# A change to a kernel

A Trainium2 kernel in raw Bass. Each change is traced through the code before it is run; then its result is given, and at the end why.

## The inputs

From the reference program:

~~~python
kernel_name = 'mk_perceiver_d1_seqx_r8_0be8db'
~~~

The reference program's inputs, by name, type and shape:

~~~text
x: float32 [1, 64, 512]
ctx_4096: float32 [1, 6272, 512]
L0_xattn_Wq: float32 [512, 4096]
L0_xattn_bq: float32 [4096]
L0_xattn_Wkv: float32 [512, 2048]
L0_xattn_bkv: float32 [2048]
L0_xattn_Wo: float32 [4096, 512]
L0_xattn_bo: float32 [512]
L0_attn_codes_attn: int32 [4, 512, 512]
L0_attn_scales_attn: float32 [4, 512, 8]
L0_attn_codes_gu: int32 [2, 1792, 512]
L0_attn_scales_gu: float32 [2, 1792, 8]
L0_attn_codes_down: int32 [512, 1792]
L0_attn_scales_down: float32 [512, 28]
L0_attn_lora_A_h: float32 [6, 16, 512]
L0_attn_lora_A_down: float32 [16, 1792]
L0_attn_lora_B_attn: float32 [4, 512, 16]
L0_attn_lora_B_gu: float32 [2, 1792, 16]
L0_attn_lora_B_down: float32 [512, 16]
L0_ffn_W_base: float32 [512, 512]
L0_ffn_b_base: float32 [512]
L0_ffn_enc0: float32 [32, 512]
L0_ffn_enc1: float32 [8, 512]
L0_ffn_coefs0: float32 [3, 512, 32]
L0_ffn_coefs1: float32 [3, 512, 8]
L0_ffn_mask0: bool [3, 512, 32]
L0_ffn_mask1: bool [3, 512, 8]
~~~

## The kernel

This version passes the check below. Parts that the changes do not touch are left out, as marked.

~~~python
from contextlib import ExitStack
import numpy as np
import concourse.bass as bass
from concourse import mybir
ALU = mybir.AluOpType
ACT = mybir.ActivationFunctionType
AX_X = mybir.AxisListType.X
F32 = mybir.dt.float32
F32R = mybir.dt.float32r
I32 = mybir.dt.int32
U16 = mybir.dt.uint16
U8 = mybir.dt.uint8
P = 128
HID = 512
KT = HID // P
TOK = 64
KEYS = 6272
D = 128
NKV = 8
G = 4
NH = NKV * G
ROWS = G * TOK
RT = ROWS // P
CT = 7
CHUNK = CT * P
NCH = KEYS // CHUNK
HALF = CHUNK // 2
SCALE = float(1.0 / np.sqrt(D))
FFN = 1792
FT = FFN // P
RANK = 16
R0, R1, NEXP = 32, 8, 3
RR = R0 + R1
QBLK = 64
NF4 = [-1.0, -0.6961928009986877, -0.5250730514526367, -0.39491748809814453, -0.28444138169288635,
       -0.18477343022823334, -0.09105003625154495, 0.0, 0.07958029955625534, 0.16093020141124725,
       0.24611230194568634, 0.33791524171829224, 0.44070982933044434, 0.5626170039176941,
       0.7229568362236023, 1.0]
TW = 512
ATT_TILES = 4 * KT
GU_COLS = 2 * FFN // TW
GU_TILES = KT * GU_COLS
NT = ATT_TILES + GU_TILES + FT
EXTRA = NT - NCH * NKV
PIECE = CHUNK // 4
PIECES = KT * (CHUNK // PIECE)
PAIR_PIECES = (5, 5, 5, 1)
EPS = 1e-5
HIGHEST = 3.0e38
def split_matmuls(nc, out, hi, lo, rhi, rlo, start=True, stop=True):
    nc.tensor.matmul(out, hi, rhi, start=start, stop=False)
    nc.tensor.matmul(out, hi, rlo, start=False, stop=False)
    return nc.tensor.matmul(out, lo, rhi, start=False, stop=stop)
def wait_apart(eng, sem, value, passed):
    eng.wait_ge(sem, value)
    eng.sem_inc(passed, 1)
def perceiver_block(nc, x, ctx_t, wq, bq, wkv, bk, bv, wo, bo, codes, scales, lora_a, lora_a_down, lora_b,
                    lora_b_down, w_base, b_base, enc, coefs, mask, fourier, ident_in, out):
    with ExitStack() as top:
        def sem(name):
            return top.enter_context(nc.semaphore(name))
        def sb(stack, name, shape, dt):
            return stack.enter_context(nc.sbuf_tensor(name, shape, dt))
        def psum(stack, name, shape):
            return stack.enter_context(nc.psum_tensor(name, shape, F32))
        weights = nc.dram_tensor("expanded_weights", [NT - EXTRA, P, TW], F32).ap()
        four_dram = nc.dram_tensor("folded_fourier", [RR, HID], F32).ap()
# ... lines 68 to 87 left out
def prologue(nc, ctx_t, x, wq, bq, wkv, bk, bv, coefs, mask, fourier, ident_in, ident, acc, denom, mins, bv_sb,
             bk_sb, four_dram, wkv_hi, wkv_lo, q_hi, q_lo, ctx_hi, ctx_lo, sem, sb, psum):
    STAGES = 3
    WQ_SLOTS = 4
    NG = NH // 8
    CTX_LOADS = KT // 2
    with ExitStack() as st:
# ... lines 95 to 121 left out
        def staged(n):
            slot = n % STAGES
            if n < KT:
                return wkv[:, n], stage[:, slot], wkv_hi[:, n], wkv_lo[:, n]
            k = 2 * (n - KT)
            place = stage[:, slot, 0:2 * CHUNK].rearrange("p (k c) -> p k c", k=2)
            return ctx_t[0, k:k + 2].rearrange("k p c -> p k c"), place, ctx_hi[:, k:k + 2], ctx_lo[:, k:k + 2]
        LOADS = KT + CTX_LOADS
# ... lines 130 to 147 left out
            def load(n):
                src, place, _, _ = staged(n)
                act.dma_start(place, src).then_inc(stage_in[n % STAGES], 16)
# ... lines 151 to 179 left out
        def _(dve):
# ... lines 181 to 194 left out
            def split_stage(n):
                _, place, hi, lo = staged(n)
                dve.wait_ge(stage_rounded, n + 1)
                nc.vector.tensor_tensor(lo, place, hi.bitcast(F32), ALU.subtract).then_inc(stage_split, 1)
            def finish_queries(g):
                dve.wait_ge(q_psum, 2 * g + 2)
                heads = q_f[:, g % 2].rearrange("p (h t) -> p h t", h=8)
                nc.vector.tensor_tensor(heads, p_q[:, g % 2].rearrange("p (h t) -> p h t", h=8),
                                        bq_sb[:, 8 * g:8 * g + 8].unsqueeze(2).broadcast_to([P, 8, TOK]),
                                        ALU.add).then_inc(q_biased, 1)
                dve.wait_ge(q_biased, g + 1)
                two = slice(2 * g, 2 * g + 2)
# ... lines 207 to 210 left out
            for n in range(LOADS):
# ... lines 212 to 214 left out
                if n == 0:
                    dve.wait_ge(folded, 1)
                    nc.vector.tensor_scalar(w_four[:], p_w[:], 0.5, None, ALU.mult).then_inc(folded_out, 1)
            finish_queries(NG - 1)
        @block.tensor
# ... lines 220 to 241 left out
def attention(nc, ctx_t, codes, scales, weights, ident, acc, denom, mins, bk_sb,
              wkv_hi, wkv_lo, q_hi, q_lo, even_hi, even_lo, sem, sb, psum):
    with ExitStack() as st:
# ... lines 245 to 252 left out
        pt_hi = sb(st, "pt_hi", [P, CT, ROWS], F32R)
        pt_lo = sb(st, "pt_lo", [P, CT, ROWS], F32R)
        o_t = sb(st, "o_t", [P, ROWS], F32)
        small = sb(st, "drop_and_bases", [P, 2 * RT], F32)
        drop, high_base = small[:, 0:RT], small[:, RT:2 * RT]
        alpha = sb(st, "alpha", [P, 4, RT], F32)
        rowsum = sb(st, "rowsum", [P, 4, RT], F32)
        scale = sb(st, "scale", [P, TW], F32)
        code = sb(st, "code", [P, TW], I32)
        bit0 = sb(st, "bit0", [P, TW], U16)
        bit1 = sb(st, "bit1", [P, TW], U16)
        bit2 = sb(st, "bit2", [P, TW], U16)
        bit3 = sb(st, "bit3", [P, TW], U16)
        code16 = sb(st, "code16", [P, TW], U16)
        leaf = sb(st, "leaf", [P, 5, TW], F32)
        p_kv = psum(st, "p_kv", [P, 2, 512])
        p_s = psum(st, "p_s", [P, 2, 512])
        p_t = psum(st, "p_t", [P, 2, 512])
# ... lines 271 to 277 left out
        pt_psum, pt_rounded, pt_split = sem("pt_psum"), sem("pt_rounded"), sem("pt_split")
        o_psum, o_out, ot_psum, ot_added = sem("o_psum"), sem("o_out"), sem("ot_psum"), sem("ot_added")
        code_in, scale_in = sem("code_in"), sem("scale_in")
        code_narrow, bit0_ready, bits_ready = sem("code_narrow"), sem("bit0_ready"), sem("bits_ready")
        low_ready, high_act, high_pool = sem("low_ready"), sem("high_act"), sem("high_pool")
        low_chosen, choice, chosen = sem("low_chosen"), sem("choice"), sem("chosen")
        scaled, weight_out, bases = sem("scaled"), sem("weight_out"), sem("bases")
        pool_passed, dve_passed = sem("pool_passed"), sem("dve_passed")
        NB = NCH * NKV
        KV_USES = CT + 4
        def v_use(s, h, t):
            return 2 + KV_USES * (4 * s + h // 2) + t
        def k_use(s, h, c):
            return 2 + KV_USES * (4 * s + h // 2) + CT + 2 * (h % 2) + c
        def v_bank(h, t):
            return (h // 2 + t) % 2
        def k_bank(h, c):
            return (h // 2 + 1 + c) % 2
        block = st.enter_context(nc.Block())
        @block.sync
        def _(sp):
            def load_ctx(s, piece, first=False):
                if not first:
                    sp.wait_ge(ctx_split, PIECES * (s - 1) + piece)
                k, q = piece // 4, piece % 4
                sp.dma_start(ctx_st[:], ctx_t[s, k, :, q * PIECE:(q + 1) * PIECE]).then_inc(ctx_in, 16)
            def codes_of(n, first=False):
                if not first:
                    sp.wait_ge(code_narrow, n)
                sp.dma_start(code[:], codes[n]).then_inc(code_in, 16)
            def scales_of(n, first=False):
                if not first:
                    sp.wait_ge(scaled, n)
                for b in range(2):
                    sp.dma_start(scale[b * QBLK:(b + 1) * QBLK, :],
                                 scales[n, b].partition_broadcast(QBLK)).then_inc(scale_in, 16)
            def tile_out(n):
                sp.wait_ge(scaled, n + 1)
                sp.dma_start(weights[n], leaf[:, 4, :]).then_inc(weight_out, 16)
            codes_of(0, True)
            scales_of(0, True)
            codes_of(1)
            def chunk(s, last):
                piece = 0
                for pair in range(NKV // 2):
                    n = NKV * s + 2 * pair
                    start = isinstance(n, int) and n == 0
                    def load(q):
                        if not last and q < PAIR_PIECES[pair]:
                            load_ctx(s + 1, piece + q, start and q == 0)
                    more = not (last and pair == NKV // 2 - 1)
                    load(0)
                    if more:
                        codes_of(n + 2)
                    load(1)
                    tile_out(n)
                    scales_of(n + 1)
                    load(2)
                    if more:
                        codes_of(n + 3)
                    load(3)
                    tile_out(n + 1)
                    if more:
                        scales_of(n + 2)
                    load(4)
                    piece += PAIR_PIECES[pair]
# ... lines 344 to 346 left out
            chunk(NCH - 1, True)
            sp.wait_ge(weight_out, 16 * NB)
        @block.gpsimd
        def _(pool):
            def split_ctx(s, piece, half):
                n, k = PIECES * (s - 1) + piece, piece // 4
                keys = slice(piece % 4 * PIECE, (piece % 4 + 1) * PIECE)
                wait_apart(pool, ctx_rounded, n + 1, pool_passed)
                nc.gpsimd.tensor_tensor(ctx_lo[half][:, k, keys], ctx_st[:], ctx_hi[half][:, k, keys].bitcast(F32),
                                        ALU.subtract).then_inc(ctx_split, 1)
            def narrow(n, first=False):
                wait_apart(pool, code_in, 16 * (n + 1), pool_passed)
                if not first:
                    wait_apart(pool, bits_ready, n, pool_passed)
                nc.gpsimd.tensor_copy(code16[:], code[:]).then_inc(code_narrow, 1)
            def leaf_of(j, slot):
                return nc.gpsimd.tensor_scalar(leaf[:, slot, :], bit0[:], NF4[2 * j + 1] - NF4[2 * j], NF4[2 * j],
                                               ALU.mult, ALU.add)
            def low_leaves(n):
                wait_apart(pool, bit0_ready, n + 1, pool_passed)
                if not (isinstance(n, int) and n == 0):
                    wait_apart(pool, scaled, n, pool_passed)
                for j in range(3):
                    leaf_of(j, j)
                leaf_of(3, 3).then_inc(low_ready, 1)
            def high_leaves(n):
                wait_apart(pool, low_chosen, n + 1, pool_passed)
                leaf_of(6, 3)
                if not (isinstance(n, int) and n == 0):
                    wait_apart(pool, weight_out, 16 * n, pool_passed)
                leaf_of(7, 4).then_inc(high_pool, 1)
            def apply_scales(n):
                wait_apart(pool, scale_in, 32 * (n + 1), pool_passed)
                wait_apart(pool, chosen, n + 1, pool_passed)
                nc.gpsimd.tensor_tensor(leaf[:, 4, :], leaf[:, 0, :], scale[:], ALU.mult).then_inc(scaled, 1)
            def add_rowsum(i, h):
                wait_apart(pool, alpha_ready, i + 1, pool_passed)
                nc.gpsimd.tensor_tensor(denom[:, h, :], denom[:, h, :], alpha[:, h % 4, :], ALU.mult).then_inc(
                    denom_scaled, 1)
                wait_apart(pool, denom_scaled, i + 1, pool_passed)
                wait_apart(pool, exp_ready, 2 * i + 2, pool_passed)
                nc.gpsimd.tensor_tensor(denom[:, h, :], denom[:, h, :], rowsum[:, h % 4, :], ALU.add)
            for j in range(2):
                m = nc.gpsimd.memset(high_base[:, j:j + 1], NF4[8 + 2 * j])
            m.then_inc(bases, 1)
            narrow(0, True)
            def chunk(s, par, last):
                piece = 0
                for pair in range(NKV // 2):
                    n = NKV * s + 2 * pair
                    def split(q):
                        if not last and q < PAIR_PIECES[pair]:
                            split_ctx(s + 1, piece + q, 1 - par)
                    low_leaves(n)
                    narrow(n + 1)
                    split(0)
                    high_leaves(n)
                    add_rowsum(n, 2 * pair)
                    apply_scales(n)
                    low_leaves(n + 1)
                    split(1)
                    if not (last and pair == NKV // 2 - 1):
                        narrow(n + 2)
                    split(2)
                    high_leaves(n + 1)
                    add_rowsum(n + 1, 2 * pair + 1)
                    split(3)
                    apply_scales(n + 1)
                    split(4)
                    piece += PAIR_PIECES[pair]
            chunk(0, 0, False)
# ... lines 418 to 424 left out
            def project_keys(bank, half, h, c, k):
                cols = slice(h * D, (h + 1) * D)
                keys = slice(c * HALF, (c + 1) * HALF)
                m = split_matmuls(nc, p_kv[:, bank, 0:HALF], wkv_hi[:, k, cols], wkv_lo[:, k, cols],
                                  ctx_hi[half][:, k, keys], ctx_lo[half][:, k, keys],
                                  start=(k == 0), stop=(k == KT - 1))
                if k == KT - 1:
                    m.then_inc(kv_psum, 1)
            def static_first(i):
                return isinstance(i, int) and i == 0
            def turn_output(i):
                pe.wait_ge(o_out, i + 1)
                if not static_first(i):
                    pe.wait_ge(ot_added, i)
                for r in range(RT):
                    m = nc.tensor.transpose(p_ot[:, r * D:(r + 1) * D], o_t[:, r * P:(r + 1) * P], ident[:])
                m.then_inc(ot_psum, 1)
            def turn_probs(i, c, skip):
                if c == 0:
                    pe.wait_ge(exp_ready, 2 * i + 2)
                if not skip:
                    pe.wait_ge(pt_split, 4 * i + c - 1)
                for t in range(2 * c, min(2 * c + 2, CT)):
                    for r in range(RT):
                        col = (t % 2) * ROWS + r * P
                        m = nc.tensor.transpose(p_t[:, c % 2, col:col + P], probs[:, r, t * P:(t + 1) * P], ident[:])
                m.then_inc(pt_psum, 1)
# ... lines 452 to 487 left out
            def block_work(s, h, half, first, last):
                i = NKV * s + h
                first = first and h == 0
                last = last and h == NKV - 1
                kuse = 0 if first else k_use(s, h, 0) - 2 - (CT if h % 2 == 0 else 0)
                scores(i, h, kuse, first)
                if not first:
                    prev_values(s, h)
                if h % 2 == 0:
                    values(s, h, half)
                nh, nhalf = ((h + 1), half) if h + 1 < NKV else (0, 1 - half)
                if not last:
                    if nh == 0:
                        pe.wait_ge(ctx_split, PIECES * (s + 1))
                    pe.wait_ge(kv_split, k_use(s, h, 0) - 1)
                    pe.wait_ge(scores_out, 4 * i + 4)
                    for k in range(KT):
                        project_keys(k_bank(h, 0), nhalf, nh, 0, k)
                    turn_probs(i, 0, first)
                    if not first:
                        turn_output(i - 1)
                    pe.wait_ge(kv_split, k_use(s, h, 1) - 1)
                    project_keys(k_bank(h, 1), nhalf, nh, 1, 0)
                    turn_probs(i, 1, first)
                    for k in range(1, KT):
                        project_keys(k_bank(h, 1), nhalf, nh, 1, k)
                    turn_probs(i, 2, False)
                    turn_probs(i, 3, False)
                else:
                    turn_output(i - 1)
                    for c in range(4):
                        turn_probs(i, c, False)
# ... lines 520 to 536 left out
        def _(act):
            def round_kv(use, dst, src, bias=None):
                act.wait_ge(kv_psum, use + 1)
                nc.scalar.activation(dst, src, ACT.Identity, bias=0.0 if bias is None else bias).then_inc(kv_rounded, 1)
            def round_keys(use, bank, nh, c):
                round_kv(use, k_hi[:, c * HALF:(c + 1) * HALF], p_kv[:, bank, 0:HALF], bk_sb[:, nh:nh + 1])
            def round_values(s, h, t):
                round_kv(v_use(s, h, t), v_hi[:, t], p_kv[:, v_bank(h, t), 0:2 * D])
            def round_probs(i, c):
                act.wait_ge(pt_psum, 4 * i + c + 1)
                n = min(2, CT - 2 * c)
                nc.scalar.activation(pt_hi[:, 2 * c:2 * c + n, :].rearrange("p t q -> p (t q)"),
                                     p_t[:, c % 2, 0:n * ROWS], ACT.Copy).then_inc(pt_rounded, 1)
            def output_out(i):
                act.wait_ge(o_psum, i + 1)
                nc.scalar.activation(o_t[:], p_o[:, 0:ROWS], ACT.Copy).then_inc(o_out, 1)
            def round_ctx(s, h, par, q, last):
                if last or q >= PAIR_PIECES[h // 2]:
                    return
                piece = sum(PAIR_PIECES[:h // 2]) + q
                act.wait_ge(ctx_in, 16 * (PIECES * s + piece + 1))
                keys = slice(piece % 4 * PIECE, (piece % 4 + 1) * PIECE)
                nc.scalar.activation(ctx_hi[1 - par][:, piece // 4, keys], ctx_st[:], ACT.Copy).then_inc(ctx_rounded, 1)
            def high_leaf(n, k):
                if k == 0:
                    act.wait_ge(low_chosen, n + 1)
                m = nc.scalar.activation(leaf[:, 1 + k, :], bit0[:], ACT.Identity, bias=high_base[:, k:k + 1],
                                         scale=NF4[9 + 2 * k] - NF4[8 + 2 * k])
                if k == 1:
                    m.then_inc(high_act, 1)
            def block_work(s, h, half, first, last):
                i = NKV * s + h
                par = h % 4
                now = 0 if half else 3
                act.wait_ge(max_ready, i + 1)
                nc.scalar.activation(alpha[:, par, :], drop, ACT.Exp).then_inc(alpha_ready, 1)
                for r in range(RT):
                    nc.scalar.activation(probs[:, r, :], probs[:, r, :], ACT.Exp, bias=mins[:, h, r, now:now + 1],
                                         scale=-1.0, accum_out=rowsum[:, par, r:r + 1]).then_inc(exp_ready, 1)
                    if r == 0 and h % 2 == 0:
                        round_values(s, h, 0)
                if not (first and h == 0):
                    output_out(i - 1)
                if h % 2 == 0:
                    for t in range(1, CT):
                        round_values(s, h, t)
                        if t == 1:
                            round_ctx(s, h, half, 0, last)
                        if t in (3, 4):
                            high_leaf(i, t - 3)
                else:
                    for k in range(2):
                        high_leaf(i, k)
                    round_ctx(s, h, half, 3, last)
                if last and h == NKV - 1:
                    for c in range(4):
                        round_probs(i, c)
                    return
                nh = (h + 1) % NKV
                round_keys(k_use(s, h, 0), k_bank(h, 0), nh, 0)
                for c in range(2):
                    round_probs(i, c)
                if h % 2 == 0:
                    round_ctx(s, h, half, 1, last)
                round_keys(k_use(s, h, 1), k_bank(h, 1), nh, 1)
                for c in range(2, 4):
                    round_probs(i, c)
                round_ctx(s, h, half, 2 if h % 2 == 0 else 4, last)
            act.wait_ge(bases, 1)
            for c in range(2):
                round_keys(c, k_bank(NKV - 1, c), 0, c)
            for h in range(NKV):
                block_work(0, h, 0, True, False)
            with act.Fori(0, NCH // 2 - 1) as s2:
                for h in range(NKV):
# ... lines 612 to 620 left out
        def _(dve):
            def split_kv(use, dst, src, hi, bias=None):
                dve.wait_ge(kv_rounded, use + 1)
                if bias is None:
                    nc.vector.tensor_tensor(dst, src, hi.bitcast(F32), ALU.subtract).then_inc(kv_split, 1)
                else:
                    nc.vector.scalar_tensor_tensor(dst, src, bias, hi.bitcast(F32), ALU.add,
                                                   ALU.subtract).then_inc(kv_split, 1)
            def split_keys(use, bank, nh, c):
                keys = slice(c * HALF, (c + 1) * HALF)
                split_kv(use, k_lo[:, keys], p_kv[:, bank, 0:HALF], k_hi[:, keys], bk_sb[:, nh:nh + 1])
            def split_probs(i, c):
                dve.wait_ge(pt_rounded, 4 * i + c + 1)
                n = min(2, CT - 2 * c)
                nc.vector.tensor_tensor(pt_lo[:, 2 * c:2 * c + n, :].rearrange("p t q -> p (t q)"),
                                        p_t[:, c % 2, 0:n * ROWS],
                                        pt_hi[:, 2 * c:2 * c + n, :].rearrange("p t q -> p (t q)").bitcast(F32),
                                        ALU.subtract).then_inc(pt_split, 1)
            def add_output(i, h):
                dve.wait_ge(alpha_ready, i + 1)
                dve.wait_ge(ot_psum, i + 1)
                par = h % 4
                for r in range(RT):
                    m = nc.vector.scalar_tensor_tensor(acc[:, h, r, :], acc[:, h, r, :], alpha[:, par, r:r + 1],
                                                       p_ot[:, r * D:(r + 1) * D], ALU.mult, ALU.add)
                m.then_inc(ot_added, 1)
            def score_stats(i, h, half):
                now = 0 if half else 3
                for c in range(2):
                    for r in range(RT):
                        bank = p_s[:, r, 0:HALF] if c == 0 else p_kv[:, k_bank((h - 1) % NKV, r), 0:HALF]
                        dve.wait_ge(scores_psum, 4 * i + 2 * c + r + 1)
                        nc.vector.tensor_scalar(probs[:, r, c * HALF:(c + 1) * HALF], bank, -SCALE, None,
                                                ALU.mult, ALU.min,
                                                accum_out=mins[:, h, r, 1 + c:2 + c]).then_inc(scores_out, 1)
                dve.wait_ge(scores_out, 4 * i + 4)
                nc.vector.tensor_reduce(mins[:, h, :, now], mins[:, h, :, half:half + 3],
                                        AX_X, ALU.min).then_inc(stat_step, 1)
                dve.wait_ge(stat_step, i + 1)
                nc.vector.tensor_tensor(drop, mins[:, h, :, now], mins[:, h, :, 3 - now], ALU.subtract).then_inc(
                    max_ready, 1)
            def take_bit0(n):
                dve.wait_ge(code_narrow, n + 1)
                if not (isinstance(n, int) and n == 0):
                    dve.wait_ge(high_act, n)
                    dve.wait_ge(high_pool, n)
                nc.vector.tensor_scalar(bit0[:], code16[:], 1, None, ALU.bitwise_and).then_inc(bit0_ready, 1)
            def take_other_bits(n):
                if not (isinstance(n, int) and n == 0):
                    dve.wait_ge(chosen, n)
                for bit, dst in ((1, bit1), (2, bit2), (3, bit3)):
                    m = nc.vector.tensor_scalar(dst[:], code16[:], 1 << bit, None, ALU.bitwise_and)
                m.then_inc(bits_ready, 1)
            def take(bit, slot, other):
                return nc.vector.copy_predicated(leaf[:, slot, :], bit[:], leaf[:, other, :])
            def low_by_bit1(n, part):
                if part == 0:
                    wait_apart(dve, bits_ready, n + 1, dve_passed)
                    wait_apart(dve, low_ready, n + 1, dve_passed)
                    take(bit1, 0, 1)
                else:
                    take(bit1, 2, 3).then_inc(choice, 1)
            def low_by_bit2(n):
                wait_apart(dve, choice, 3 * n + 1, dve_passed)
                take(bit2, 0, 2).then_inc(low_chosen, 1)
            def high_by_bit1(n, part):
                if part == 0:
                    wait_apart(dve, high_act, n + 1, dve_passed)
                    take(bit1, 1, 2)
                else:
                    wait_apart(dve, high_pool, n + 1, dve_passed)
                    take(bit1, 3, 4).then_inc(choice, 1)
            def high_by_bit2(n):
                wait_apart(dve, choice, 3 * n + 2, dve_passed)
                take(bit2, 1, 3).then_inc(choice, 1)
            def all_by_bit3(n):
                wait_apart(dve, choice, 3 * n + 3, dve_passed)
                take(bit3, 0, 1).then_inc(chosen, 1)
            def block_work(s, h, half, first, last):
                i = NKV * s + h
                score_stats(i, h, half)
                if not (first and h < 2):
                    add_output(i - 2, (h - 2) % NKV)
                if h % 2 == 0:
                    if first and h == 0:
                        take_bit0(i)
                        take_other_bits(i)
                    for t in range(CT):
                        split_kv(v_use(s, h, t), v_lo[:, t], p_kv[:, v_bank(h, t), 0:2 * D], v_hi[:, t])
                        if t < 2:
                            low_by_bit1(i, t)
                        if t == 2:
                            low_by_bit2(i)
                        if t == 5:
                            high_by_bit1(i, 0)
                    high_by_bit1(i, 1)
                    high_by_bit2(i)
                    all_by_bit3(i)
                    take_bit0(i + 1)
                    take_other_bits(i + 1)
                else:
                    low_by_bit2(i)
                if last and h == NKV - 1:
                    for part in range(2):
                        high_by_bit1(i, part)
                    split_probs(i, 0)
                    split_probs(i, 1)
                    high_by_bit2(i)
                    all_by_bit3(i)
                    add_output(i - 1, (h - 1) % NKV)
                    split_probs(i, 2)
                    split_probs(i, 3)
                    return
                nh = (h + 1) % NKV
                if h % 2 == 1:
                    for part in range(2):
                        high_by_bit1(i, part)
                    high_by_bit2(i)
                    all_by_bit3(i)
                split_keys(k_use(s, h, 0), k_bank(h, 0), nh, 0)
                if h % 2 == 1:
                    take_bit0(i + 1)
                split_probs(i, 0)
                split_probs(i, 1)
                if h % 2 == 0:
                    low_by_bit1(i + 1, 0)
                split_keys(k_use(s, h, 1), k_bank(h, 1), nh, 1)
                if h % 2 == 0:
                    low_by_bit1(i + 1, 1)
                split_probs(i, 2)
                if h % 2 == 1:
                    take_other_bits(i + 1)
                split_probs(i, 3)
            for c in range(2):
                split_keys(c, k_bank(NKV - 1, c), 0, c)
# ... lines 756 to 767 left out
def tail(nc, codes, scales, wo, bo, weights, lora_a, lora_a_down, lora_b, lora_b_down, w_base, b_base, enc, out,
         ident, x, acc, denom, bv_sb, four_dram, sem, sb, psum):
    PAIRS = (NH + NT - EXTRA) // 2
    WB = 12
    GU_FIRST = ATT_TILES
    GU_PAIRS = GU_COLS // 2
    GU_STEPS = GU_PAIRS + 1
    LAST = GU_COLS - 1
    UPPER = slice(TOK, 2 * TOK)
    LOWER = slice(0, TOK)
    XW = EXTRA * TW
    with ExitStack() as st:
# ... lines 780 to 824 left out
        WO_BANK, TURN_BANK, RANK_BANK, QKV_BANK, DOWN_BANK = 2, 3, 4, 5, 7
        GU_BANKS = (5, 6)
# ... lines 827 to 835 left out
        SUMMED = range(NH // 2, NH // 2 + 3 * KT // 2)
        names = {}
        def slot_source(n):
            if 2 * n < NH:
                return wo[2 * n:2 * n + 2].rearrange("t p c -> p t c")
            tile = 2 * n - NH
            pair, k = divmod((tile - GU_FIRST) // 2, KT)
            if 0 <= pair < GU_PAIRS and tile >= GU_FIRST:
                group = weights[GU_FIRST + 2 * KT * pair:GU_FIRST + 2 * KT * (pair + 1)]
                return group.rearrange("(j k) p c -> k p j c", j=2)[k]
            return weights[tile:tile + 2].rearrange("t p c -> p t c")
        def step(name):
            if name not in names:
                names[name] = sem(name)
            return names[name]
# ... lines 851 to 887 left out
            def load_table(function, place):
                nc.scalar.activation(spare[:, place:place + 1], ident[:, 0:1], function)
            def root(n):
                act.wait_ge(step(f"variance{n}"), 1)
                nc.scalar.activation(mv[:, n, 3:4], mv[:, n, 2:3], ACT.Sqrt).then_inc(step(f"deviation{n}"), 1)
# ... lines 893 to 918 left out
            def divide(h):
                for r in range(RT):
                    m = nc.vector.tensor_scalar(acc[:, h, r, :], acc[:, h, r, :], rden[:, h, r:r + 1], None, ALU.mult)
                m.then_inc(step("divided"), 1)
            def attention_t(h):
                dve.wait_ge(step("attn_turned"), h + 1)
                nc.vector.tensor_scalar(ot[:, h, :], pb[h % 2][:, 0:ROWS], bv_sb[:, h:h + 1], None,
                                        ALU.add).then_inc(step("attn_t"), 1)
# ... lines 927 to 931 left out
            def extra_bits():
                dve.wait_ge(step("extra_narrow"), 1)
                for bit in range(4):
                    m = nc.vector.tensor_scalar(x_bits[:, bit, :], x_code16[:], 1 << bit, None, ALU.bitwise_and)
                m.then_inc(step("extra_bits"), 1)
            half = KT // 2
            def sum_q_k(n):
                q, k = NH // 2 + n, NH // 2 + half + n
                for p in (q, k):
                    dve.wait_ge(w_in[p % WB], 16 * (p // WB + 1))
                nc.vector.tensor_tensor(qkv_sum[:, 2 * n:2 * n + 2], wring[:, q % WB], wring[:, k % WB],
                                        ALU.add).then_inc(step("q_k_summed"), 1)
            def sum_v(n):
                p = NH // 2 + 2 * half + n
                dst = qkv_sum[:, 2 * n:2 * n + 2]
                dve.wait_ge(step("q_k_summed"), n + 1)
                dve.wait_ge(w_in[p % WB], 16 * (p // WB + 1))
                nc.vector.tensor_tensor(dst, dst, wring[:, p % WB], ALU.add).then_inc(step("qkv_summed"), 1)
            sum_q_k(0)
            def take(bit, slot, other):
                return nc.vector.copy_predicated(x_leaf[:, slot, :], x_bits[:, bit, :], x_leaf[:, other, :])
            def extra_by_bit1():
                for j in range(0, 8, 2):
                    dve.wait_ge(step("extra_leaves"), j + 2)
                    m = take(1, j, j + 1)
                m.then_inc(step("by_bit1"), 1)
            def extra_by_bit2():
                dve.wait_ge(step("by_bit1"), 1)
                for j in range(0, 8, 4):
                    m = take(2, j, j + 2)
                m.then_inc(step("by_bit2"), 1)
            def extra_by_bit3():
                dve.wait_ge(step("by_bit2"), 1)
                take(3, 0, 4).then_inc(step("extra_chosen"), 1)
            def add_halves(dst, bank, other, name):
                nc.vector.tensor_tensor(dst[:], bank[UPPER, :], other[:], ALU.add).then_inc(step(name), 1)
                dve.wait_ge(step(name), 1)
# ... lines 969 to 986 left out
            def turned(name, dst, bank):
                dve.wait_ge(step(f"{name}_turned"), 1)
                nc.vector.tensor_copy(dst[:], bank[:, 0:KT * TOK].rearrange("p (k t) -> p k t", k=KT)).then_inc(
                    step(f"{name}_t"), 1)
# ... lines 991 to 1070 left out
        def _(pe):
            used = [0]
            HALVES = (LOWER, UPPER)
            def stream(bank, lhs, first, last=False, upper_done=False):
                n = used[0]
                used[0] += 1
                pe.wait_ge(w_in[n % WB], 16 * (n // WB + 1))
                for j in range(2):
                    m = nc.tensor.matmul(bank[HALVES[j], :], lhs[j], wring[:, n % WB, j], start=first,
                                         stop=(last or (upper_done and j == 1)))
                m.then_inc(w_used, 1)
            def turn(name, src, dst):
                for k in range(KT):
                    m = nc.tensor.transpose(dst[:, k * TOK:(k + 1) * TOK], src[:, k * P:(k + 1) * P],
                                            ident[0:TOK, 0:TOK])
                m.then_inc(step(f"{name}_turned"), 1)
            def into_rank(dst, lhs, rhs, name):
                for k in range(len(lhs)):
                    m = nc.tensor.matmul(dst, lhs[k], rhs[k], start=(k == 0), stop=(k == len(lhs) - 1))
                m.then_inc(step(name), 1)
            wo_psum, qkv_psum, down_psum = pb[WO_BANK], pb[QKV_BANK], pb[DOWN_BANK]
            def turn_attention(h):
                pe.wait_ge(step("divided"), h + 1)
                if h >= 2:
                    pe.wait_ge(step("attn_t"), h - 1)
                for r in range(RT):
                    m = nc.tensor.transpose(pb[h % 2][:, r * P:(r + 1) * P], acc[:, h, r, :], ident[:])
                m.then_inc(step("attn_turned"), 1)
# ... lines 1099 to 1137 left out
            def turn_gated(c):
                pe.wait_ge(step("h_ready"), c + 1)
                if c >= 2:
                    pe.wait_ge(step("h_t"), c - 1)
                for j in range(2 if c < GU_PAIRS else 1):
                    m = nc.tensor.transpose(pb[c % 2][:, j * P:(j + 1) * P], gate[:, c % 2, 4, j * P:(j + 1) * P],
                                            ident[:])
                m.then_inc(step("h_turned"), 1)
# ... lines 1146 to 1178 left out
            def low_down(first, last):
                for t in range(first, last):
                    m = nc.tensor.matmul(pb[RANK_BANK][0:RANK, 0:TOK], lad[:, t], ht[:, t], start=(t == 0),
                                         stop=(t == FT - 1))
                return m
# ... lines 1184 to 1215 left out
def fourier_matrix(n):
    t = np.arange(n)
    rows = np.zeros((n, n))
    rows[0] = 1.0 / np.sqrt(n)
    for f in range(1, (n - 1) // 2 + 1):
        rows[2 * f - 1] = np.sqrt(2.0 / n) * np.cos(2 * np.pi * f * t / n)
        rows[2 * f] = np.sqrt(2.0 / n) * np.sin(2 * np.pi * f * t / n)
    rows[n - 1] = (1.0 - 2.0 * (t % 2)) / np.sqrt(n)
    return rows.astype(np.float32)
def kernel(**inputs):
# ... lines 1226 to 1230 left out
    def k_tiles(m):
        return m.reshape(-1, P, m.shape[1]).transpose(1, 0, 2)
    def weight_tiles(m):
        o, i = m.shape
        return m.T.reshape(i // P, P, o // TW, TW).transpose(0, 2, 1, 3).reshape(-1, P, TW)
    def scale_tiles(m):
        o, b = m.shape
        return m.T.reshape(b // 2, 2, o // TW, TW).transpose(0, 2, 1, 3).reshape(-1, 2, TW)
    def all_tiles(f, att, gate_up, down):
        both = gate_up.reshape(2, GU_COLS, TW // 2, -1).transpose(1, 0, 2, 3).reshape(GU_COLS, TW, -1)
        return _np.concatenate([f(m) for m in att] + [f(m) for m in both] + [f(down)])
# ... lines 1242 to 1275 left out
    for name, m in laid.items():
        m = _np.ascontiguousarray(m)
        arrays[f"in_{name}"] = m
        args.append(nc.dram_tensor(f"in_{name}", m.shape, _mybir.dt.from_np(m.dtype), kind="ExternalInput").ap())
    args.append(nc.dram_tensor("out_x", (TOK, HID), _mybir.dt.float32, kind="ExternalOutput").ap())
# ... lines 1281 to 1284 left out
~~~

## The check

Each version is built for the chip and then run in the instruction-level simulator with its race detector on. The run must end, and the outputs must be finite and agree with the reference within bounds. A version can fail by a data race, a semaphore race, a deadlock, NaN or inf, wrong values, a read of memory that it has not written, or a refusal by the build. The simulator fills memory that was never written with NaN and refuses most reads of bytes that still belong to an earlier tile. The race detector takes semaphore waits and drains, with what follows from them, as order. Queue order serves between TensorE's matmuls and transposes, except in the row-tile case below; on another engine it does not order a compute instruction's write after an earlier compute instruction's read, whatever the distance. It also counts as data races, when nothing orders them, two engines on one PSUM bank and 32-partition quadrant, reads included; two matmuls from different row tiles of one tiling mode into one bank and quadrant; and two Pool instructions in which different Q7 cores both read or both write the same 16 partitions, the cores being counted from each operand's start partition. A wait on an engine's compute instruction covers its earlier compute instructions. Most reads of SBUF or PSUM bytes last written under another tensor's name are refused, padding included.

## Change 1, to the kernel above

~~~diff
--- before.py
+++ after.py
@@ -10,6 +10,7 @@
 I32 = mybir.dt.int32
 U16 = mybir.dt.uint16
 U8 = mybir.dt.uint8
+BF16 = mybir.dt.bfloat16
 P = 128
 HID = 512
 KT = HID // P
@@ -37,6 +38,13 @@
        0.24611230194568634, 0.33791524171829224, 0.44070982933044434, 0.5626170039176941,
        0.7229568362236023, 1.0]
 TW = 512
+ZERO = 8
+def lines_above():
+    return [(NF4[p + 1] - NF4[p], NF4[p] - (NF4[p + 1] - NF4[p]) * (p - ZERO)) for p in (8, 10, 12, 14)]
+def lines_below():
+    slopes = [NF4[p] - NF4[p + 1] for p in (0, 2, 4)] + [(NF4[5] - NF4[7]) / 2.0]
+    return [(a, -NF4[p] - a * (p - ZERO)) for a, p in zip(slopes, (0, 2, 4, 6))]
+LINES = lines_above() + lines_below()
 ATT_TILES = 4 * KT
 GU_COLS = 2 * FFN // TW
 GU_TILES = KT * GU_COLS
@@ -253,18 +261,14 @@
         pt_hi = sb(st, "pt_hi", [P, CT, ROWS], F32R)
         pt_lo = sb(st, "pt_lo", [P, CT, ROWS], F32R)
         o_t = sb(st, "o_t", [P, ROWS], F32)
-        small = sb(st, "drop_and_bases", [P, 2 * RT], F32)
-        drop, high_base = small[:, 0:RT], small[:, RT:2 * RT]
+        small = sb(st, "drop_and_offsets", [P, RT + 4], F32)
+        drop, offsets = small[:, 0:RT], small[:, RT:RT + 4]
         alpha = sb(st, "alpha", [P, 4, RT], F32)
         rowsum = sb(st, "rowsum", [P, 4, RT], F32)
         scale = sb(st, "scale", [P, TW], F32)
         code = sb(st, "code", [P, TW], I32)
-        bit0 = sb(st, "bit0", [P, TW], U16)
-        bit1 = sb(st, "bit1", [P, TW], U16)
-        bit2 = sb(st, "bit2", [P, TW], U16)
-        bit3 = sb(st, "bit3", [P, TW], U16)
-        code16 = sb(st, "code16", [P, TW], U16)
-        leaf = sb(st, "leaf", [P, 5, TW], F32)
+        code16 = sb(st, "code16", [P, TW], BF16)
+        slots = sb(st, "slots", [P, 7, TW], F32)
         p_kv = psum(st, "p_kv", [P, 2, 512])
         p_s = psum(st, "p_s", [P, 2, 512])
         p_t = psum(st, "p_t", [P, 2, 512])
@@ -278,13 +282,13 @@
         pt_psum, pt_rounded, pt_split = sem("pt_psum"), sem("pt_rounded"), sem("pt_split")
         o_psum, o_out, ot_psum, ot_added = sem("o_psum"), sem("o_out"), sem("ot_psum"), sem("ot_added")
         code_in, scale_in = sem("code_in"), sem("scale_in")
-        code_narrow, bit0_ready, bits_ready = sem("code_narrow"), sem("bit0_ready"), sem("bits_ready")
-        low_ready, high_act, high_pool = sem("low_ready"), sem("high_act"), sem("high_pool")
-        low_chosen, choice, chosen = sem("low_chosen"), sem("choice"), sem("chosen")
-        scaled, weight_out, bases = sem("scaled"), sem("weight_out"), sem("bases")
-        pool_passed, dve_passed = sem("pool_passed"), sem("dve_passed")
+        code_narrow, offsets_ready = sem("code_narrow"), sem("offsets_ready")
+        act_lines, pool_lines, merged, joined = sem("act_lines"), sem("pool_lines"), sem("merged"), sem("joined")
+        scaled, weight_out = sem("scaled"), sem("weight_out")
+        pool_passed = sem("pool_passed")
         NB = NCH * NKV
         KV_USES = CT + 4
+        ACT_LINES = ((1, 1), (2, 2), (4, 4), (5, 5))
         def v_use(s, h, t):
             return 2 + KV_USES * (4 * s + h // 2) + t
         def k_use(s, h, c):
@@ -313,7 +317,7 @@
                                  scales[n, b].partition_broadcast(QBLK)).then_inc(scale_in, 16)
             def tile_out(n):
                 sp.wait_ge(scaled, n + 1)
-                sp.dma_start(weights[n], leaf[:, 4, :]).then_inc(weight_out, 16)
+                sp.dma_start(weights[n], slots[:, 3, :]).then_inc(weight_out, 16)
             codes_of(0, True)
             scales_of(0, True)
             codes_of(1)
@@ -329,9 +333,9 @@
                     load(0)
                     if more:
                         codes_of(n + 2)
-                    load(1)
                     tile_out(n)
                     scales_of(n + 1)
+                    load(1)
                     load(2)
                     if more:
                         codes_of(n + 3)
@@ -357,28 +361,30 @@
             def narrow(n, first=False):
                 wait_apart(pool, code_in, 16 * (n + 1), pool_passed)
                 if not first:
-                    wait_apart(pool, bits_ready, n, pool_passed)
-                nc.gpsimd.tensor_copy(code16[:], code[:]).then_inc(code_narrow, 1)
-            def leaf_of(j, slot):
-                return nc.gpsimd.tensor_scalar(leaf[:, slot, :], bit0[:], NF4[2 * j + 1] - NF4[2 * j], NF4[2 * j],
-                                               ALU.mult, ALU.add)
-            def low_leaves(n):
-                wait_apart(pool, bit0_ready, n + 1, pool_passed)
-                if not (isinstance(n, int) and n == 0):
+                    wait_apart(pool, act_lines, 4 * n, pool_passed)
+                    wait_apart(pool, pool_lines, 4 * n, pool_passed)
+                nc.gpsimd.tensor_scalar(code16[:], code[:], -float(ZERO), None, ALU.add).then_inc(code_narrow, 1)
+            def line(j, slot):
+                nc.gpsimd.tensor_scalar(slots[:, slot, :], code16[:], LINES[j][0], LINES[j][1], ALU.mult,
+                                        ALU.add).then_inc(pool_lines, 1)
+            def first_lines(n, first=False):
+                wait_apart(pool, code_narrow, n + 1, pool_passed)
+                if not first:
                     wait_apart(pool, scaled, n, pool_passed)
-                for j in range(3):
-                    leaf_of(j, j)
-                leaf_of(3, 3).then_inc(low_ready, 1)
-            def high_leaves(n):
-                wait_apart(pool, low_chosen, n + 1, pool_passed)
-                leaf_of(6, 3)
-                if not (isinstance(n, int) and n == 0):
+                line(0, 0)
+                line(6, 6)
+                if not first:
                     wait_apart(pool, weight_out, 16 * n, pool_passed)
-                leaf_of(7, 4).then_inc(high_pool, 1)
-            def apply_scales(n):
+                line(3, 3)
+            def last_line(n):
+                wait_apart(pool, merged, 6 * n + 1, pool_passed)
+                line(7, 1)
+            def join(n):
+                wait_apart(pool, merged, 6 * n + 6, pool_passed)
+                nc.gpsimd.tensor_tensor(slots[:, 0, :], slots[:, 0, :], slots[:, 4, :], ALU.subtract).then_inc(joined, 1)
                 wait_apart(pool, scale_in, 32 * (n + 1), pool_passed)
-                wait_apart(pool, chosen, n + 1, pool_passed)
-                nc.gpsimd.tensor_tensor(leaf[:, 4, :], leaf[:, 0, :], scale[:], ALU.mult).then_inc(scaled, 1)
+                wait_apart(pool, joined, n + 1, pool_passed)
+                nc.gpsimd.tensor_tensor(slots[:, 3, :], slots[:, 0, :], scale[:], ALU.mult).then_inc(scaled, 1)
             def add_rowsum(i, h):
                 wait_apart(pool, alpha_ready, i + 1, pool_passed)
                 nc.gpsimd.tensor_tensor(denom[:, h, :], denom[:, h, :], alpha[:, h % 4, :], ALU.mult).then_inc(
@@ -386,10 +392,11 @@
                 wait_apart(pool, denom_scaled, i + 1, pool_passed)
                 wait_apart(pool, exp_ready, 2 * i + 2, pool_passed)
                 nc.gpsimd.tensor_tensor(denom[:, h, :], denom[:, h, :], rowsum[:, h % 4, :], ALU.add)
-            for j in range(2):
-                m = nc.gpsimd.memset(high_base[:, j:j + 1], NF4[8 + 2 * j])
-            m.then_inc(bases, 1)
+            for k, (j, _) in enumerate(ACT_LINES):
+                m = nc.gpsimd.memset(offsets[:, k:k + 1], LINES[j][1])
+            m.then_inc(offsets_ready, 1)
             narrow(0, True)
+            first_lines(0, True)
             def chunk(s, par, last):
                 piece = 0
                 for pair in range(NKV // 2):
@@ -397,21 +404,23 @@
                     def split(q):
                         if not last and q < PAIR_PIECES[pair]:
                             split_ctx(s + 1, piece + q, 1 - par)
-                    low_leaves(n)
+                    more = not (last and pair == NKV // 2 - 1)
+                    last_line(n)
                     narrow(n + 1)
                     split(0)
-                    high_leaves(n)
                     add_rowsum(n, 2 * pair)
-                    apply_scales(n)
-                    low_leaves(n + 1)
+                    join(n)
+                    first_lines(n + 1)
                     split(1)
-                    if not (last and pair == NKV // 2 - 1):
+                    split(2)
+                    last_line(n + 1)
+                    if more:
                         narrow(n + 2)
-                    split(2)
-                    high_leaves(n + 1)
+                    split(3)
                     add_rowsum(n + 1, 2 * pair + 1)
-                    split(3)
-                    apply_scales(n + 1)
+                    join(n + 1)
+                    if more:
+                        first_lines(n + 2)
                     split(4)
                     piece += PAIR_PIECES[pair]
             chunk(0, 0, False)
@@ -557,13 +566,13 @@
                 act.wait_ge(ctx_in, 16 * (PIECES * s + piece + 1))
                 keys = slice(piece % 4 * PIECE, (piece % 4 + 1) * PIECE)
                 nc.scalar.activation(ctx_hi[1 - par][:, piece // 4, keys], ctx_st[:], ACT.Copy).then_inc(ctx_rounded, 1)
-            def high_leaf(n, k):
-                if k == 0:
-                    act.wait_ge(low_chosen, n + 1)
-                m = nc.scalar.activation(leaf[:, 1 + k, :], bit0[:], ACT.Identity, bias=high_base[:, k:k + 1],
-                                         scale=NF4[9 + 2 * k] - NF4[8 + 2 * k])
-                if k == 1:
-                    m.then_inc(high_act, 1)
+            def lines(n, first=False):
+                act.wait_ge(code_narrow, n + 1)
+                if not first:
+                    act.wait_ge(joined, n)
+                for k, (j, slot) in enumerate(ACT_LINES):
+                    nc.scalar.activation(slots[:, slot, :], code16[:], ACT.Identity, bias=offsets[:, k:k + 1],
+                                         scale=LINES[j][0]).then_inc(act_lines, 1)
             def block_work(s, h, half, first, last):
                 i = NKV * s + h
                 par = h % 4
@@ -582,11 +591,7 @@
                         round_values(s, h, t)
                         if t == 1:
                             round_ctx(s, h, half, 0, last)
-                        if t in (3, 4):
-                            high_leaf(i, t - 3)
                 else:
-                    for k in range(2):
-                        high_leaf(i, k)
                     round_ctx(s, h, half, 3, last)
                 if last and h == NKV - 1:
                     for c in range(4):
@@ -602,9 +607,11 @@
                 for c in range(2, 4):
                     round_probs(i, c)
                 round_ctx(s, h, half, 2 if h % 2 == 0 else 4, last)
-            act.wait_ge(bases, 1)
+                lines(i + 1)
+            act.wait_ge(offsets_ready, 1)
             for c in range(2):
                 round_keys(c, k_bank(NKV - 1, c), 0, c)
+            lines(0, True)
             for h in range(NKV):
                 block_work(0, h, 0, True, False)
             with act.Fori(0, NCH // 2 - 1) as s2:
@@ -659,97 +666,62 @@
                 dve.wait_ge(stat_step, i + 1)
                 nc.vector.tensor_tensor(drop, mins[:, h, :, now], mins[:, h, :, 3 - now], ALU.subtract).then_inc(
                     max_ready, 1)
-            def take_bit0(n):
-                dve.wait_ge(code_narrow, n + 1)
-                if not (isinstance(n, int) and n == 0):
-                    dve.wait_ge(high_act, n)
-                    dve.wait_ge(high_pool, n)
-                nc.vector.tensor_scalar(bit0[:], code16[:], 1, None, ALU.bitwise_and).then_inc(bit0_ready, 1)
-            def take_other_bits(n):
-                if not (isinstance(n, int) and n == 0):
-                    dve.wait_ge(chosen, n)
-                for bit, dst in ((1, bit1), (2, bit2), (3, bit3)):
-                    m = nc.vector.tensor_scalar(dst[:], code16[:], 1 << bit, None, ALU.bitwise_and)
-                m.then_inc(bits_ready, 1)
-            def take(bit, slot, other):
-                return nc.vector.copy_predicated(leaf[:, slot, :], bit[:], leaf[:, other, :])
-            def low_by_bit1(n, part):
-                if part == 0:
-                    wait_apart(dve, bits_ready, n + 1, dve_passed)
-                    wait_apart(dve, low_ready, n + 1, dve_passed)
-                    take(bit1, 0, 1)
+            def larger(slot, other):
+                nc.vector.tensor_tensor(slots[:, slot, :], slots[:, slot, :], slots[:, other, :], ALU.max).then_inc(merged, 1)
+            def larger_or_zero(slot, other):
+                nc.vector.scalar_tensor_tensor(slots[:, slot, :], slots[:, slot, :], 0.0, slots[:, other, :], ALU.max,
+                                               ALU.max).then_inc(merged, 1)
+            def merge(n, k):
+                if k == 0:
+                    dve.wait_ge(pool_lines, 4 * n + 1)
+                    dve.wait_ge(act_lines, 4 * n + 2)
+                    larger_or_zero(0, 1)
+                elif k == 1:
+                    dve.wait_ge(pool_lines, 4 * n + 3)
+                    larger(2, 3)
+                elif k == 2:
+                    dve.wait_ge(merged, 6 * n + 2)
+                    larger(0, 2)
+                elif k == 3:
+                    dve.wait_ge(act_lines, 4 * n + 4)
+                    larger_or_zero(4, 5)
+                elif k == 4:
+                    dve.wait_ge(pool_lines, 4 * n + 4)
+                    larger(6, 1)
                 else:
-                    take(bit1, 2, 3).then_inc(choice, 1)
-            def low_by_bit2(n):
-                wait_apart(dve, choice, 3 * n + 1, dve_passed)
-                take(bit2, 0, 2).then_inc(low_chosen, 1)
-            def high_by_bit1(n, part):
-                if part == 0:
-                    wait_apart(dve, high_act, n + 1, dve_passed)
-                    take(bit1, 1, 2)
-                else:
-                    wait_apart(dve, high_pool, n + 1, dve_passed)
-                    take(bit1, 3, 4).then_inc(choice, 1)
-            def high_by_bit2(n):
-                wait_apart(dve, choice, 3 * n + 2, dve_passed)
-                take(bit2, 1, 3).then_inc(choice, 1)
-            def all_by_bit3(n):
-                wait_apart(dve, choice, 3 * n + 3, dve_passed)
-                take(bit3, 0, 1).then_inc(chosen, 1)
+                    dve.wait_ge(merged, 6 * n + 5)
+                    larger(4, 6)
             def block_work(s, h, half, first, last):
                 i = NKV * s + h
                 score_stats(i, h, half)
                 if not (first and h < 2):
                     add_output(i - 2, (h - 2) % NKV)
                 if h % 2 == 0:
-                    if first and h == 0:
-                        take_bit0(i)
-                        take_other_bits(i)
                     for t in range(CT):
                         split_kv(v_use(s, h, t), v_lo[:, t], p_kv[:, v_bank(h, t), 0:2 * D], v_hi[:, t])
-                        if t < 2:
-                            low_by_bit1(i, t)
-                        if t == 2:
-                            low_by_bit2(i)
-                        if t == 5:
-                            high_by_bit1(i, 0)
-                    high_by_bit1(i, 1)
-                    high_by_bit2(i)
-                    all_by_bit3(i)
-                    take_bit0(i + 1)
-                    take_other_bits(i + 1)
+                        if t < 6:
+                            merge(i, t)
                 else:
-                    low_by_bit2(i)
+                    for k in range(4):
+                        merge(i, k)
                 if last and h == NKV - 1:
-                    for part in range(2):
-                        high_by_bit1(i, part)
                     split_probs(i, 0)
                     split_probs(i, 1)
-                    high_by_bit2(i)
-                    all_by_bit3(i)
+                    merge(i, 4)
+                    merge(i, 5)
                     add_output(i - 1, (h - 1) % NKV)
                     split_probs(i, 2)
                     split_probs(i, 3)
                     return
                 nh = (h + 1) % NKV
-                if h % 2 == 1:
-                    for part in range(2):
-                        high_by_bit1(i, part)
-                    high_by_bit2(i)
-                    all_by_bit3(i)
                 split_keys(k_use(s, h, 0), k_bank(h, 0), nh, 0)
-                if h % 2 == 1:
-                    take_bit0(i + 1)
                 split_probs(i, 0)
                 split_probs(i, 1)
-                if h % 2 == 0:
-                    low_by_bit1(i + 1, 0)
+                if h % 2 == 1:
+                    merge(i, 4)
+                    merge(i, 5)
                 split_keys(k_use(s, h, 1), k_bank(h, 1), nh, 1)
-                if h % 2 == 0:
-                    low_by_bit1(i + 1, 1)
                 split_probs(i, 2)
-                if h % 2 == 1:
-                    take_other_bits(i + 1)
                 split_probs(i, 3)
             for c in range(2):
                 split_keys(c, k_bank(NKV - 1, c), 0, c)
~~~

### Trace

1. Hunks in order.
- Constants: BF16, `ZERO = 8`, `LINES` (four slope/offset pairs above, four below).
- Tensors: `small` grows from 4 to 6 floats and now holds `offsets`; `bit0`..`bit3` go; `code16` turns BF16; `leaf` (5 slots) becomes `slots` (7).
- Semaphores: bit and leaf ones replaced by `offsets_ready`, `act_lines`, `pool_lines`, `merged`, `joined`; `dve_passed` goes.
- SP: `tile_out` sends `slots[:, 3]`; `load(1)` moves behind `tile_out(n)` and `scales_of(n + 1)`.
- Pool: `narrow`, `first_lines`, `last_line`, `join`, new order in `chunk`.
- ACT: `lines(n)` at the block end and once before the blocks.
- DVE: `merge(n, 0..5)` replaces the selections.

2. Do the lines rebuild NF4? Above zero the steps are .0813, .0852, .0918, .1028, .1219, .1603, .277: increasing, so the table is convex. The chords through (8,9), (10,11), (12,13), (14,15) are exact at their own points and lower elsewhere. At code 7 the first gives .0796 - .0813 < 0, and the zero in `larger_or_zero` wins. Negated below zero: 1, .696, .525, .395, .284, .185, .091, 0. Chords (0,1), (2,3), (4,5) are exact. The last has slope -.0924 through code 6: at 5 it gives .1834 < .1848, at 7 -.0013, at 8 -.0938. Code 6 on chord (4,5) is .0851 < .0911. Thus max(0, above) - max(0, below) equals NF4 up to fp32 rounding. Codes minus 8 span -8..7, exact in bf16.

3. Slot map. Pool writes line 0 in slot 0, 6 in 6, 3 in 3, 7 in 1; ACT writes 1 in 1, 2 in 2, 4 in 4, 5 in 5. `merge` forms slot 0 = max(0, l0, l1), slot 2 = max(l2, l3), slot 0 = max of those; slot 4 = max(0, l4, l5), slot 6 = max(l6, l7), slot 4 = max. `join` subtracts slot 4 from slot 0. All eight lines enter once, with the right sign.

4. Counts for n = 0: `pool_lines` 1, 2, 3 come from lines 0, 6, 3 and 4 from line 7; `act_lines` 1..4 from slots 1, 2, 4, 5. `merge(0,0)` waits 1 and 2: l0, l1 and also l2 are there. `merge(0,1)` waits `pool_lines` 3. k=2 waits `merged` 2, k=3 `act_lines` 4, k=4 `pool_lines` 4, k=5 `merged` 5. At n = 27 the bases are 108 and 162, the same offsets; at n = 55 the totals end at 224 and 336. Each of these semaphores has one incrementing engine, so no wait can be met by a different source.

5. Is slot 1 safe with two writers per tile? `last_line(n)` waits `merged` 6n+1, after `larger_or_zero(0, 1)` read ACT's line. ACT's next write waits `joined` n, and `join` waited `merged` 6n+6 of its tile, so merge 4 has read line 7. Slots 2, 4, 5 follow the same chain; `joined` also covers Pool's read of slot 4. Closed by `act.wait_ge(joined, n)`.

6. Pool reuse: slot 0 is rewritten after `wait_apart(pool, scaled, n, ...)`, so the multiplication's read is over. Slot 6's readers were covered by `merged` in `join`. Slot 3 is read by DMA, and line 3 waits `weight_out` 16n. Inside `join` the second operation waits `joined`, so its read of slot 0 is ordered. `code16` is rewritten only after `act_lines` 4n and `pool_lines` 4n, all eight readers.

7. Did a removed wait protect something else? ACT rewrites `alpha[:, par]` and `rowsum` every fourth block, while Pool's `add_rowsum` reads them and its last add increments nothing. ACT used to meet Pool through `low_chosen`. Now `lines(i)` ends block i-1 with `joined` i, and `add_rowsum(i-1)` precedes `join(i-1)`; the wait covers earlier Pool instructions. DVE's read of alpha for i-4 is behind `max_ready`. The `denom` read eight blocks later is behind `scaled`.

8. Deadlock, first pair. SP reaches `tile_out(0)` before `load(1)`, and ACT stops at `round_ctx` q=1 inside block 0 until that load. Does `join(0)` need anything later on ACT? It needs `merged` 6: DVE does these among split_kv t=0..5, fed by `round_values` 0..5, all ahead of q=1. `lines(0)` ran before the blocks. Pool's prior items are `last_line(0)`, `narrow(1)`, `split(0)` (q=0, at t=1) and `add_rowsum(0)`. Nothing points back.

9. Second half of the pair. `load(3)` stands behind `codes_of(3)`, which waits `code_narrow` 3, from `narrow(2)` after `last_line(1)`, which needs `merged` 7. DVE issues `merge(1,0)` after `score_stats(1)`; it needs `lines(1)`, at the end of ACT block 0 behind q=2, and `first_lines(1)`. Pool's `split(1)` and `split(2)` use q=1 and q=2, both in ACT block 0. ACT may stand at q=3 meanwhile; `alpha_ready`, both exps and `output_out(0)` precede it. No cycle.

10. `load(4)` stands behind `tile_out(1)`, so `merged` 12. Merges 4 and 5 in the odd block follow `split_probs(1,1)`, which needs `round_probs` 0 and 1, ahead of q=4 on ACT. Pool's `split(3)` goes before `join(1)` and uses q=3. `first_lines(2)` needs `weight_out` 32 from that `tile_out(1)`, and only then does `split(4)` run. ACT's `lines(2)` after q=4 needs `joined` 2. Closed by SP's order.

11. A middle trip, s = 3: `n = 24 + 2*pair`; `load(0)` waits for all earlier splits, and the same chains recur with no first-case exemptions. For add_output(i-2) in an odd block, the transpose comes from `turn_output(i-2)` in PE block i-1, ahead of ACT's q=3. PE bodies `scores`, `values`, `prev_values` are partly left out, but the change adds no wait on PE.

12. Last pair, n = 54: `narrow(55)` runs, code 55 having been requested in the prior pair; `narrow(56)` and `first_lines(56)` are cut by `more`; ACT returns before `lines(56)`; DVE runs merges 0..3, then 4 and 5. `weight_out` reaches 896 = 16·56.

13. Space: bits release 4·1024 = 4096 bytes, slots add 2·2048 = 4096, and `small` adds 8 bytes before padding. The total cannot be formed, but growth is 8 bytes. Every slot is written under its own name before a merge reads it. `offsets` are set by four memsets, and ACT waits `offsets_ready`.

14. Operands: Pool's int32 to bf16 `tensor_scalar` and bf16 to fp32 lines are in SBUF with immediates; ACT takes a `[P, 1]` fp32 bias; DVE's max operations use SBUF operands starting at partition 0. The Trainium skill says VectorE converts on load and computes in fp32, and bars Pool from PSUM; no new operand is there. No bf16 accumulator appears.

15. Weighing: arithmetic, counts, reuse and the wait graph close. The riskiest new access is slot 1's double use, closed by `merged` 6n+1 and `joined` n. Remaining doubt is the omitted loop lines and builder acceptance of the conversion. The forecast is a pass.

Verdict before the run: it passes the check (chance of passing: 85 in 100).

### Result

The version passed the check. It also gave the right result on a Trainium2 chip.

## Why change 1 passed

A near version failed with a data race:

~~~text
RaceCondition: Single-core race (core 0)
WRITE(code16) without proper synchronization with prior op READ(code16) which is Pool instruction #25, but this WRITE is only synchronized with Pool instructions through #22.
Prior Instruction I-812 :  PL TensorScalarPtr out=[dt.float32@slots_set+512:[[3584, 128], [1, 512]]] in=[dt.bfloat16@code16_set:[[512, 128], [1, 512]], -0.09238671511411667, -0.09372339397668839] op0=AluOpType.mult reverse0=False op1=AluOpType.add reverse1=False apply_transpose=False is_tensor_scalar_addr=False is_scalar_tensor_tensor=False is_tensor_tensor_scan=False negate_second_output=False  update:S[pool_lines]++1
[cut]
~~~

From that version to this one:

~~~diff
--- before.py
+++ after.py
@@ -286,5 +286,5 @@
         act_lines, pool_lines, merged, joined = sem("act_lines"), sem("pool_lines"), sem("merged"), sem("joined")
         scaled, weight_out = sem("scaled"), sem("weight_out")
-        pool_passed, dve_passed = sem("pool_passed"), sem("dve_passed")
+        pool_passed = sem("pool_passed")
         NB = NCH * NKV
         KV_USES = CT + 4
@@ -363,4 +363,5 @@
                 if not first:
                     wait_apart(pool, act_lines, 4 * n, pool_passed)
+                    wait_apart(pool, pool_lines, 4 * n, pool_passed)
                 nc.gpsimd.tensor_scalar(code16[:], code[:], -float(ZERO), None, ALU.add).then_inc(code_narrow, 1)
             def line(j, slot):
~~~

The weak place is `code16`. In each pair Pool issues `last_line(n)`, whose `line(7, 1)` reads `code16`, and then `narrow(n + 1)`, which overwrites it. Both are Pool instructions, and the check's stated rule is that queue order outside TensorE does not order a write after an earlier read.

The line that orders them is `wait_apart(pool, pool_lines, 4 * n, pool_passed)` in `narrow`. Each `line` increments `pool_lines`, so `narrow(1)` waits for 4, the increment of `line(7, 1)`, and `narrow(2)` for 8. ACT's four reads are covered separately by `act_lines` 4n.

The near version lacks only that Pool wait; its other difference is the unused `dve_passed`. Its message names a WRITE of `code16` against the READ by Pool instruction #25. The read's output is `slots_set+512`, which is slot 1, and its slope -0.0923867 is `LINES[7]`, so it is `line(7, 1)`. The write is likely the next `narrow`. It was ordered only through Pool #22, likely line 0, since `last_line` waits `merged` 6n+1 and that merge waits `pool_lines` 4n+1.

The slots hold by `merged`, `joined`, `scaled` and `weight_out`. The near version on a chip: not run.

The trace in hindsight. Step 6 decided it: "`code16` is rewritten only after `act_lines` 4n and `pool_lines` 4n, all eight readers", the wait whose absence raced in the near version. One value is false: step 2 says "at 8 -.0938"; the offset is -0.09372, so -.0937, and the finding stands since zero wins there. The other counts hold on recounting: 108 and 162 at n = 27, totals 224 and 336, `weight_out` 896, 4096 bytes released and added.

The pass settles step 15's doubts for this run: the omitted loop lines and the builder's acceptance of the int32 to bf16 conversion. Step 11 rested partly on left-out PE bodies.

To carry over. When a change makes one Pool instruction read a buffer that a later Pool instruction overwrites, check that the write waits, directly or through another engine's waits, on a semaphore reached by the last such read or by a later Pool compute instruction, or that an explicit drain stands between them, since the checker takes no order from the Pool queue there.
